# A change to a kernel

A Trainium2 kernel in Tile. Each change is traced through the code before it is run; then its result is given, and at the end why.

## The inputs

From the reference program:

~~~python
kernel_name = 'mk_metaformer_d2_conv_nchw128_0a6681'
~~~

The reference program's inputs, by name, type and shape:

~~~text
x: float32 [2, 128, 64, 64]
L0_conv_b1_offw: float32 [2, 128, 1, 1]
L0_conv_b1_offb: float32 [2]
L0_conv_b1_modw: float32 [1, 128, 1, 1]
L0_conv_b1_modb: float32 [1]
L0_conv_b1_regw: float32 [256, 128, 1, 1]
L0_conv_b1_gng: float32 [256]
L0_conv_b1_gnb: float32 [256]
L0_conv_b2_offw: float32 [2, 128, 1, 1]
L0_conv_b2_offb: float32 [2]
L0_conv_b2_modw: float32 [1, 128, 1, 1]
L0_conv_b2_modb: float32 [1]
L0_conv_b2_regw: float32 [256, 128, 1, 1]
L0_conv_b2_gng: float32 [256]
L0_conv_b2_gnb: float32 [256]
L0_conv_b3_offw: float32 [18, 128, 3, 3]
L0_conv_b3_offb: float32 [18]
L0_conv_b3_modw: float32 [9, 128, 3, 3]
L0_conv_b3_modb: float32 [9]
L0_conv_b3_regw: float32 [256, 128, 3, 3]
L0_conv_b3_gng: float32 [256]
L0_conv_b3_gnb: float32 [256]
L0_conv_b4_offw: float32 [98, 128, 7, 7]
L0_conv_b4_offb: float32 [98]
L0_conv_b4_modw: float32 [49, 128, 7, 7]
L0_conv_b4_modb: float32 [49]
L0_conv_b4_regw: float32 [256, 128, 7, 7]
L0_conv_b4_gng: float32 [256]
L0_conv_b4_gnb: float32 [256]
L0_conv_pool_w: float32 [256, 128, 1, 1]
L0_conv_pool_gng: float32 [256]
L0_conv_pool_gnb: float32 [256]
L0_conv_fuse_w: float32 [128, 1280, 1, 1]
L0_conv_fuse_gng: float32 [128]
L0_conv_fuse_gnb: float32 [128]
L0_ffn_router_w: float32 [128, 8]
L0_ffn_router_b: float32 [8]
L0_ffn_expert_w: float32 [8, 128, 128]
L0_ffn_expert_b: float32 [8, 128]
L1_conv_in_proj_w: float32 [512, 128]
L1_conv_dwconv_w: float32 [512, 1, 5, 5]
L1_conv_conv1d_w: float32 [256, 1, 4]
L1_conv_conv1d_b: float32 [256]
L1_conv_x_proj_w: float32 [40, 256]
L1_conv_dt_proj_w: float32 [256, 8]
L1_conv_dt_proj_b: float32 [256]
L1_conv_A_log: float32 [256, 16]
L1_conv_D: float32 [256]
L1_conv_out_proj_w: float32 [128, 256]
L1_conv_ca_fc1_w: float32 [16, 256]
L1_conv_ca_fc2_w: float32 [256, 16]
L1_conv_sa_conv_w: float32 [1, 2, 7]
L1_ffn_gate_w: float32 [64, 128]
L1_ffn_gate_b: float32 [64]
L1_ffn_weight1: float32 [64, 129, 512]
L1_ffn_weight2: float32 [64, 513, 128]
~~~

## The kernel

This version passes the check below. Parts that the changes do not touch are left out, as marked.

~~~python
import functools
from collections import deque
from contextlib import ExitStack
import concourse.bass as bass
import concourse.tile as tile
from concourse import mybir
from concourse._compat import with_exitstack
F32 = mybir.dt.float32
I32 = mybir.dt.int32
AF = mybir.ActivationFunctionType
ALU = mybir.AluOpType
AX = mybir.AxisListType
PSUM = bass.MemoryType.PSUM
ET = mybir.EngineType
DRAM = bass.MemoryType.DRAM
P = 128
B = 2
C = 128
H = W = 64
N = H * W
NT = N // P
GT = 4
OT = 2
HT = 30
NG = NT // GT
BRANCH = [(1, 0), (1, 0), (3, 1), (7, 3)]
TAPS = [(j, ky, kx, p) for j, (k, p) in enumerate(BRANCH) for ky in range(k) for kx in range(k)]
NTAP = len(TAPS)
FIRST = [0, 1, 2, 11]
NO = 3 * NTAP
RS = 10
TW = H + 3
E0 = 8
E1 = 64
HID = 512
DS = 16
LC = 512
CONV_TAPS = [(ky, kx) for ky in range(7) for kx in range(7)]
RING = [(ky, kx) for ky, kx in CONV_TAPS if 2 <= ky <= 4 and 2 <= kx <= 4 and (ky, kx) != (3, 3)]
OUTER = [(ky, kx) for ky, kx in CONV_TAPS if not (2 <= ky <= 4 and 2 <= kx <= 4)]
LINEAR = (-0.41456760816817084, 0.9999999999999997)
SQUARES = [
# ... lines 43 to 47 left out
class Env:
    def __init__(self, tc, ctx, d):
        self.tc, self.nc, self.d = tc, tc.nc, d
        cp = ctx.enter_context(tc.tile_pool(name="const", bufs=1))
        nc = self.nc
        self.ident = cp.tile([P, P], F32, name="ident")
        nc.sync.dma_start(out=self.ident, in_=d["c_ident"])
        self.gm16 = cp.tile([P, P], F32, name="gm16")
        nc.sync.dma_start(out=self.gm16, in_=d["c_gm16"])
        self.gm8 = cp.tile([P, P], F32, name="gm8")
        nc.sync.dma_start(out=self.gm8, in_=d["c_gm8"])
        self.zero = cp.tile([P, 1024], F32, name="zero")
        nc.vector.memset(self.zero, 0.0)
def rstd_of(nc, out, var, eps):
    nc.vector.tensor_scalar(out, var, eps, None, ALU.add)
    nc.scalar.activation(out, out, AF.Sqrt)
    nc.vector.reciprocal(out, out)
def token_norm_gen(env, pool, tag, src, dst, eps):
    nc = env.nc
    st = pool.tile([P, GT, 6], F32, name=tag + "_st", tag=tag + "_st")
    mv = pool.tile([P, GT, 2], F32, name=tag + "_mv", tag=tag + "_mv")
    rs = pool.tile([P, GT], F32, name=tag + "_rs", tag=tag + "_rs")
# ... lines 70 to 80 left out
def token_norm(*args):
    for _ in token_norm_gen(*args):
        pass
def transpose4(nc, ident, ps, srcs):
    for j, s in enumerate(srcs):
        nc.tensor.transpose(ps[:, j, :], s, ident)
def group_coefs_gen(env, pool, pp, mv, gamma, beta, gm, k, eps, tag):
    nc = env.nc
    new = lambda t: pool.tile([P, k], F32, name=f"{tag}_{t}", tag=f"{tag}_{t}")
    m, v, mg, d, sc, sh = (new(t) for t in ("m", "v", "mg", "d", "sc", "sh"))
    ps = pp.tile([P, 2, k], F32, name=tag + "_ps", tag="m")
    nc.vector.tensor_copy(m, mv[:, :, 0])
    nc.tensor.matmul(ps[:, 0, :], gm, m, start=True, stop=True)
    yield
    nc.vector.tensor_copy(mg, ps[:, 0, :])
    nc.vector.tensor_tensor(d, m, mg, ALU.subtract)
    nc.vector.tensor_tensor(d, d, d, ALU.mult)
    nc.vector.tensor_tensor(d, d, mv[:, :, 1], ALU.add)
    nc.tensor.matmul(ps[:, 1, :], gm, d, start=True, stop=True)
    yield
    nc.vector.tensor_copy(v, ps[:, 1, :])
    rstd_of(nc, v, v, eps)
    yield
# ... lines 104 to 108 left out
    def __init__(self):
        self.todo = deque()
    def add(self, *gens):
        self.todo.extend(gens)
    def step(self):
        while self.todo:
            try:
                next(self.todo[0])
                return
            except StopIteration:
                self.todo.popleft()
    def drain(self):
        while self.todo:
            self.step()
def mixed(gens, n):
    todo, live = deque(gens), deque()
    while todo or live:
        if todo and len(live) < n:
            live.append(todo.popleft())
        gen = live.popleft()
        try:
            next(gen)
            live.append(gen)
            yield
        except StopIteration:
            pass
def together(gens, n):
    for _ in mixed(gens, n):
        pass
class L0Conv:
    def __init__(self, env, ctx, x1):
        tc, nc, d = env.tc, env.nc, env.d
        self.env, self.x1 = env, x1
        pool = lambda name, bufs, **kw: ctx.enter_context(tc.tile_pool(name=name, bufs=bufs, **kw))
        wp = pool("l0w", 1)
        self.dp = pool("l0d", 1, space=DRAM)
        self.gn = wp.tile([P, 2, 10], F32, name="gn")
        self.gnf = wp.tile([P, 2], F32, name="gnf")
        self.stats = [wp.tile([P, 8, NG, 6], F32, name=f"stats{b}") for b in range(B)]
        self.xm = [wp.tile([P, 1], F32, name=f"xm{b}") for b in range(B)]
        self.table = [self.dp.tile([TW * TW, 4 * C], F32, name=f"table{b}", tag=f"table{b}") for b in range(B)]
        self.yd = [self.dp.tile([8, P, N], F32, name=f"yd{b}", tag=f"yd{b}") for b in range(B)]
        self.xp = [self.dp.tile([P, H + 6, W + 6], F32, name=f"xp{b}", tag=f"xp{b}") for b in range(B)]
        self.fd = [self.dp.tile([P, N], F32, name=f"fd{b}", tag=f"fd{b}") for b in range(B)]
        dram = lambda name, shape, dt: self.dp.tile(shape, dt, name=name, tag=name)
# ... lines 154 to 156 left out
    def open_offsets(self, pool):
        wp = pool("l0a", 1)
        self.wcen = wp.tile([P, NO], F32, name="wcen")
        self.wring = wp.tile([P, 8, 174], F32, name="wring")
        self.wout = wp.tile([P, 40, 147], F32, name="wout")
        self.obias = wp.tile([P, NO], F32, name="obias")
        self.base = wp.tile([P, OT, 2 * NTAP], F32, name="base")
        self.ring = wp.tile([P, 7, RS + 1, W], F32, name="ring")
        self.padc = [wp.tile([P, 8, W + 6], F32, name=f"padc{i}") for i in range(2)]
        self.xsum = wp.tile([P, NG], F32, name="xsum")
        self.sp = pool("l0n", 1)
        self.op = pool("l0o", 1)
    def load_weights(self):
        nc, d = self.env.nc, self.env.d
        nc.scalar.dma_start(out=self.wcen, in_=d["wcen"])
        nc.scalar.dma_start(out=self.wring, in_=d["wring"])
        nc.scalar.dma_start(out=self.wout, in_=d["wout"])
        nc.scalar.dma_start(out=self.obias, in_=d["obias"].partition_broadcast(P))
        nc.scalar.dma_start(out=self.base, in_=d["c_base"])
        nc.scalar.dma_start(out=self.gn, in_=d["gn"])
        nc.scalar.dma_start(out=self.gnf, in_=d["gnf"])
        nc.scalar.dma_start(out=self.regw, in_=d["regw"])
# ... lines 179 to 192 left out
    def norm(self, b, pp, tag):
        for g in range(NG):
            yield from self.norm_group(b, g, self.sp, pp, tag)
        yield from self.norm_end(b)
    def norm_group(self, b, g, sp, pp, tag):
# ... lines 198 to 200 left out
        xc = sp.tile([P, 512], F32, name="xc")
        nc.sync.dma_start(out=xc, in_=env.d["x"][b, :, g * 512 : (g + 1) * 512])
        yield
        pt = pp.tile([P, GT, P], F32, name="nrm_pt", tag=tag)
        transpose4(nc, env.ident, pt, [xc[:, j * P : (j + 1) * P] for j in range(GT)])
        xn = sp.tile([P, GT, C], F32, name="xn")
# ... lines 207 to 209 left out
        pb = pp.tile([P, GT, P], F32, name="pad_pt", tag=tag)
# ... lines 211 to 225 left out
    def norm_end(self, b):
        nc = self.env.nc
        xm = self.xm[b]
        nc.vector.tensor_reduce(xm, self.xsum, AX.X, ALU.add)
        nc.vector.tensor_scalar(xm, xm, 1.0 / N, None, ALU.mult)
        self.normed.add(b)
        yield
    def offset_stream(self, runs):
        nc = self.env.nc
        chain = iter(())
        for b, g, dst in runs:
# ... lines 237 to 243 left out
            for k in range(GT):
# ... lines 245 to 255 left out
                if k % OT == 0:
                    raw = self.op.tile([P, OT, NO], F32, name="raw")
                nc.vector.tensor_tensor(raw[:, k % OT, :], self.po, self.obias, ALU.add)
                yield
                if k % OT == OT - 1:
                    for _ in chain:
                        yield
                    o = slice(k - OT + 1, k + 1)
                    store = (b, g, idx, w4) if dst is None and k == GT - 1 else None
                    chain = self.corners(g * GT + k - OT + 1, raw, idx[:, o, :], w4[:, o, :, :], store)
        for _ in chain:
            yield
    def rows(self, b, y0, n):
        stage = self.sp.tile([P, 8, W + 6], F32, name="stage", bufs=1)
        self.env.nc.sync.dma_start(out=stage[:, :n, :], in_=self.xp[b][:, y0 : y0 + n, :])
        return stage
    def to_ring(self, stage, s, n):
        nc = self.env.nc
        for kx in range(7):
            nc.scalar.copy(self.ring[:, kx, s : s + n, :], stage[:, :n, kx : kx + W])
        if s == 0 and n == 2:
            nc.scalar.copy(self.ring[:, :, RS, :], self.ring[:, :, 0, :])
    def products(self, r0):
        nc = self.env.nc
        po = self.po = self.p_f.tile([P, NO], F32, name="po")
        def win(ky, kx):
            s = (r0 + ky) % RS
            return self.ring[:, kx, s : s + 2, :].rearrange("p y x -> p (y x)")
# ... lines 284 to 291 left out
    def corners(self, t0, raw, idx, w4, store):
        nc, sp = self.env.nc, self.op
        yxm = sp.tile([P, 3, OT, NTAP], F32, name="yxm")
        for i, (k, _) in enumerate(BRANCH):
            o, n = 3 * FIRST[i], k * k
            for s in range(3):
# ... lines 298 to 302 left out
                elif s == 1:
                    nc.vector.tensor_tensor(dst, bs, src, ALU.add)
                else:
                    nc.scalar.activation(dst, src, AF.Sigmoid)
            if i % 2:
# ... lines 308 to 311 left out
        ii = sp.tile([P, n], I32, name="ii")
        fl = sp.tile([P, n], F32, name="fl")
        up = sp.tile([P, n], F32, name="up")
        fr = sp.tile([P, n], F32, name="fr")
# ... lines 316 to 326 left out
        wy = sp.tile([P, 2, n], F32, name="wy")
# ... lines 328 to 330 left out
        row = sp.tile([P, n], F32, name="row")
        nc.vector.tensor_scalar(row, fl[:, 0:n], float(TW), float(2 * TW + 2), ALU.mult, ALU.add)
        nc.vector.tensor_tensor(idx.rearrange("p j t -> p (j t)"), row, fl[:, n:], ALU.add)
        yield
        wf = w4.rearrange("p j t q -> p (j t) q")
        for q in range(4):
            wx = (fr if q % 2 else up)[:, n:]
            nc.vector.tensor_tensor(wf[:, :, q], wy[:, q // 2, :], wx, ALU.mult)
            if q % 2:
                yield
        if store:
            b, g, idx, w4 = store
            nc.sync.dma_start(out=self.idxd[b, g], in_=idx)
            nc.sync.dma_start(out=self.w4d[b, g], in_=w4)
        yield
    def new_group(self, pool):
        w4 = pool.tile([P, GT, NTAP, 4], F32, name="w4")
        idx = pool.tile([P, GT, NTAP], I32, name="idx")
        return idx, w4
    def load_group(self, b, g):
        nc = self.env.nc
        idx, w4 = self.new_group(self.ip)
        nc.sync.dma_start(out=idx, in_=self.idxd[b, g])
        nc.sync.dma_start(out=w4, in_=self.w4d[b, g])
        return idx, w4
    def run(self, build, after):
        env, tc, nc = self.env, self.env.tc, self.env.nc
        pools = lambda ctx: lambda name, bufs, **kw: ctx.enter_context(tc.tile_pool(name=name, bufs=bufs, **kw))
        with ExitStack() as ctx:
            pool = pools(ctx)
            self.regw = pool("l0rw", 1).tile([P, NTAP, 256], F32, name="regw")
            self.ip = pool("l0i", 2)
            self.vp = pool("l0v", 4)
            self.stp = pool("l0s", 2)
            first = ctx.enter_context(ExitStack())
            self.open_offsets(pools(first))
            for i in range(2):
                nc.vector.memset(self.padc[i], 0.0)
            self.zero_table(0)
            with (
                tc.tile_pool(name="nrm", bufs=3) as sp,
                tc.tile_pool(name="nrmp", bufs=4, space=PSUM) as pp,
            ):
                together([self.norm_group(0, g, sp, pp, "nrm") for g in range(NG)], 3)
            self.load_weights()
            self.zero_table(1)
            for _ in self.norm_end(0):
                pass
            self.p_w = pool("l0pw", 1, space=PSUM)
            self.p_r = pool("l0pr", 1, space=PSUM)
            self.p_t = pool("l0pt", 1, space=PSUM)
            self.p_o = pool("l0py", 2, space=PSUM)
            psum = ctx.enter_context(ExitStack())
            self.p_m = pools(psum)("l0pm", 1, space=PSUM)
            self.p_f = pools(psum)("l0po", 1, space=PSUM)
            cur = self.new_group(self.ip)
            for _ in self.offset_stream([(0, 0, cur)]):
                pass
            conv, rest = Side(), Side()
            self.late = None
            rest.add(self.norm(1, self.p_m, "misc"), build)
            ahead = {}
            def runs():
                for g in range(1, NG):
                    ahead[g] = self.new_group(self.ip)
                    yield 0, g, ahead[g]
                    yield 1, g - 1, None
                yield 1, NG - 1, None
            conv.add(self.offset_stream(runs()))
            for g in range(NG):
                self.sample(0, g, *cur, conv, rest, 2)
                cur = ahead.get(g + 1)
            conv.drain()
            rest.drain()
            psum.close()
            first.close()
            side = ctx.enter_context(tc.tile_pool(name="l0ps", bufs=2, space=PSUM))
            rest.add(after(0, side))
            cur = self.load_group(1, 0)
            for g in range(NG):
                nxt = self.load_group(1, g + 1) if g + 1 < NG else None
                self.sample(1, g, *cur, conv, rest, 1)
                cur = nxt
            self.late()
            rest.drain()
    def sample(self, b, g, idx, w4, conv, rest, pace):
        env, nc = self.env, self.env.nc
        pw = None
        for br, (k, _) in enumerate(BRANCH):
            for t in range(FIRST[br], FIRST[br] + k * k):
                tw = t % HT
                if tw == 0:
                    pw = self.p_w.tile([P, GT, HT, 4], F32, name="pw")
                    nc.vector.tensor_copy(pw, w4[:, :, t : t + HT, :])
                v = self.vp.tile([P, GT, 4 * C], F32, name="v")
                for j in range(GT):
                    nc.gpsimd.indirect_dma_start(
                        out=v[:, j, :],
                        out_offset=None,
                        in_=self.table[b],
                        in_offset=bass.IndirectOffsetOnAxis(ap=idx[:, j, t : t + 1], axis=0),
                    )
                v4 = v.rearrange("p j (q c) -> p j q c", q=4)
                w = lambda q: pw[:, :, tw, q : q + 2].unsqueeze(3).to_broadcast([P, GT, 2, C])
                low = self.p_r.tile([P, GT, 2, C], F32, name="low")
                up = v4[:, :, 0:2, :]
                nc.vector.tensor_tensor(low, v4[:, :, 2:4, :], w(2), ALU.mult)
                nc.vector.tensor_tensor(up, up, w(0), ALU.mult)
                nc.vector.tensor_tensor(up, up, low, ALU.add)
                conv.step()
                for _ in range(pace):
                    rest.step()
                if self.late:
                    self.late()
                pt = self.p_t.tile([P, GT, P], F32, name="pst")
                for j in range(GT):
                    for q in range(2):
                        nc.tensor.matmul(
                            pt[:, j, :],
                            v4[:, j, q, :],
                            env.ident,
                            is_transpose=True,
                            start=j == 0 and q == 0,
                            stop=j == GT - 1 and q == 1,
                        )
                st = self.stp.tile([P, 512], F32, name="st")
                nc.scalar.copy(st, pt.rearrange("p j t -> p (j t)"))
                self.late = functools.partial(self.product, b, g, br, t, st)
    def product(self, b, g, br, t, st):
        nc = self.env.nc
        first, last = t == FIRST[br], t == FIRST[br] + BRANCH[br][0] ** 2 - 1
        if first:
            self.out = [self.p_o.tile([P, 512], F32, name="out") for _ in range(2)]
        for half in range(2):
            nc.tensor.matmul(
                self.out[half], self.regw[:, t, half * P : (half + 1) * P], st, start=first, stop=last
            )
        if last:
            for half in range(2):
                r = 2 * br + half
                ys = self.stp.tile([P, 512], F32, name="ys")
                nc.scalar.copy(ys, self.out[half])
                nc.vector.bn_stats(self.stats[b][:, r, g, :], ys)
                nc.sync.dma_start(out=self.yd[b][r, :, g * 512 : (g + 1) * 512], in_=ys)
    def finish(self, b, fp, sp, pp, cs):
        env, nc, d = self.env, self.env.nc, self.env.d
        x1, stats, xm = self.x1[b], self.stats[b], self.xm[b]
        ps = lambda shape, name: pp.tile(shape, F32, name=name, tag="m")
        fw = fp.tile([P, 10, C], F32, name="fw")
        pw = fp.tile([P, 256], F32, name="pwl")
        nc.sync.dma_start(out=fw, in_=d["fuse_w"])
        nc.sync.dma_start(out=pw, in_=d["pool_w"])
        mv = fp.tile([P, 10, 2], F32, name="mv")
        for i in range(8):
            nc.vector.bn_aggr(mv[:, i, :], stats[:, i, :, :])
            if i % 4 == 3:
                yield
        nc.vector.memset(mv[:, 8:10, 1], 0.0)
        px = ps([P, 2], "px")
        for half in range(2):
            nc.tensor.matmul(px[:, half : half + 1], pw[:, half * P : (half + 1) * P], xm, start=True, stop=True)
        nc.vector.tensor_copy(mv[:, 8:10, 0], px)
        yield
        coefs = group_coefs_gen(env, fp, pp, mv, self.gn[:, 0, :], self.gn[:, 1, :], env.gm16, 10, 1e-5, "ga")
        sc, sh = yield from coefs
        x5 = fp.tile([P, 2], F32, name="x5")
        nc.vector.tensor_tensor(x5, mv[:, 8:10, 0], sc[:, 8:10], ALU.mult)
        nc.vector.tensor_tensor(x5, x5, sh[:, 8:10], ALU.add)
        nc.vector.tensor_scalar(x5, x5, 0.0, None, ALU.max)
        yield
        pf = ps([P, 1], "pf")
        for half in range(2):
            nc.tensor.matmul(pf, fw[:, 8 + half, :], x5[:, half : half + 1], start=half == 0, stop=half == 1)
        fv = fp.tile([P, 1], F32, name="fv")
        nc.vector.tensor_copy(fv, pf)
        yield
        nk = N // cs
        fst = fp.tile([P, nk, 6], F32, name="fst")
        for g in range(nk):
            cut = slice(g * cs, (g + 1) * cs)
            yc = sp.tile([P, 8, cs], F32, name="yc")
            nc.sync.dma_start(out=yc, in_=self.yd[b][:, :, cut].rearrange("r p t -> p r t"))
            yield
            po = ps([P, cs], "pfo")
            for i in range(10):
                if i >= 2:
                    nc.tensor.matmul(po, fw[:, i - 2, :], yc[:, i - 2, :], start=i == 2, stop=i == 9)
                if i < 8:
                    nc.scalar.activation(
                        yc[:, i, :], yc[:, i, :], AF.Relu, bias=sh[:, i : i + 1], scale=sc[:, i : i + 1]
                    )
                if i % 2:
                    yield
            fa = sp.tile([P, 512], F32, name="fa")
            nc.scalar.activation(fa[:, :cs], po, AF.Identity, bias=fv)
            nc.vector.bn_stats(fst[:, g, :], fa[:, :cs])
            nc.sync.dma_start(out=self.fd[b][:, cut], in_=fa[:, :cs])
        yield
        fmv = fp.tile([P, 1, 2], F32, name="fmv")
        nc.vector.bn_aggr(fmv[:, 0, :], fst)
        coefs = group_coefs_gen(env, fp, pp, fmv, self.gnf[:, 0:1], self.gnf[:, 1:2], env.gm8, 1, 1e-5, "gf")
        sc, sh = yield from coefs
        for g in range(NG):
            cut = slice(g * 512, (g + 1) * 512)
            xc = sp.tile([P, 512], F32, name="xr")
            nc.sync.dma_start(out=xc, in_=d["x"][b, :, cut])
            fa = sp.tile([P, 512], F32, name="fa")
            nc.sync.dma_start(out=fa, in_=self.fd[b][:, cut])
            yield
            nc.scalar.activation(fa, fa, AF.Relu, bias=sh, scale=sc)
            nc.vector.tensor_tensor(xc, fa, xc, ALU.add)
            nc.sync.dma_start(out=x1[:, cut], in_=xc)
            yield
class L0Ffn:
    def __init__(self, env, dp, wp, gp):
        nc, d = env.nc, env.d
        self.env, self.dp, self.gp = env, dp, gp
        self.rw = wp.tile([P, E0], F32, name="rw")
        self.rb = wp.tile([P, E0], F32, name="rb")
        self.ew = wp.tile([P, E0 * C], F32, name="ew")
        self.eb = wp.tile([E0, C], F32, name="eb")
        self.tri = wp.tile([P, E0, E0], F32, name="tri")
        nc.sync.dma_start(out=self.rw, in_=d["router_w"])
        nc.sync.dma_start(out=self.rb, in_=d["router_b"].partition_broadcast(P))
        nc.sync.dma_start(out=self.ew, in_=d["expert_w"])
        nc.sync.dma_start(out=self.eb, in_=d["expert_b"].rearrange("o (e c) -> (o e) c", c=C))
        nc.sync.dma_start(out=self.tri, in_=d["c_tri"].partition_broadcast(P))
    def group(self, b, g, x1, x2, sp, pp):
        env, nc = self.env, self.env.nc
        bank = lambda shape, name: pp.tile(shape, F32, name=name, tag="m")
        xt = sp.tile([P, GT, C], F32, name="xt")
        xc = sp.tile([P, GT, P], F32, name="xc")
        nc.sync.dma_start(out=xc.rearrange("p j t -> p (j t)"), in_=x1[:, g * 512 : (g + 1) * 512])
        yield
# ... lines 565 to 568 left out
        xn = sp.tile([P, GT, C], F32, name="xn")
# ... lines 570 to 572 left out
        xnt = sp.tile([P, GT, P], F32, name="xnt")
# ... lines 574 to 579 left out
        lg = sp.tile([P, GT, E0], F32, name="lg")
        nc.vector.tensor_tensor(lg, pl, self.rb.unsqueeze(1).to_broadcast([P, GT, E0]), ALU.add)
        s1 = sp.tile([P, GT], F32, name="s1")
# ... lines 583 to 591 left out
        gt = sp.tile(big, F32, name="gt")
        eq = sp.tile(big, F32, name="eq")
# ... lines 594 to 598 left out
        rank = sp.tile([P, GT, E0], F32, name="rank")
        nc.vector.tensor_reduce(rank, gt, AX.X, ALU.add)
        yield
        gate = sp.tile([P, GT, E0], F32, name="gate")
# ... lines 603 to 610 left out
        gtr = sp.tile([E0, GT, P], F32, name="gtr")
        nc.scalar.copy(gtr, pg)
        gd = self.dp.tile([E0, 512], F32, name=f"gd{b}_{g}", tag=f"gd{b}_{g}")
        nc.sync.dma_start(out=gd, in_=gtr.rearrange("e j t -> e (j t)"))
        gb = sp.tile([P, E0, 512], F32, name="gb")
# ... lines 616 to 639 left out
PH, PW = 8, 6
KP = (PH + 4) * (PW + 4)
NI, NJ = H // PH, (W + PW - 1) // PW
NPATCH = NI * NJ
NPOS = PH * PW
CG = 64
TB = 1
BCB = 6
def view(ap, offset, dims):
    return bass.AP(ap.tensor, ap.offset + offset, [list(ap.ap[0])] + [list(x) for x in dims])
# ... lines 650 to 668 left out
class L1Conv:
    def __init__(self, env, dp, wp, x2, x3):
        nc, d = env.nc, env.d
        self.env, self.dp, self.x2, self.x3 = env, dp, x2, x3
        self.pos = dp.tile([512 // CG, KP, NPOS, CG], F32, name="pos")
        def load(name, shape, src=None):
            t = wp.tile(shape, F32, name="w_" + name)
            nc.sync.dma_start(out=t, in_=d[name] if src is None else src)
            return t
        self.wp = wp
# ... lines 679 to 684 left out
        self.fc1 = wp.tile([CG, 4, 16], F32, name="fc1")
# ... lines 686 to 689 left out
        self.sqb = wp.tile([P, len(SQUARES)], F32, name="sqb")
        for i, (_, t, _) in enumerate(SQUARES):
# ... lines 692 to 694 left out
        self.xsd = [self.dp.tile([256, 3 + N], F32, name=f"xsd{b}", tag=f"xsd{b}") for b in range(B)]
        self.zsd = [self.dp.tile([256, N], F32, name=f"zsd{b}", tag=f"zsd{b}") for b in range(B)]
        self.att = [self.dp.tile([2, N + 6], F32, name=f"att{b}", tag=f"att{b}") for b in range(B)]
        self.sad = [self.dp.tile([1, N], F32, name=f"sad{b}", tag=f"sad{b}") for b in range(B)]
        self.w1 = [wp.tile([P, 2, 4], F32, name=f"w1_{b}") for b in range(B)]
# ... lines 700 to 705 left out
    def convs(self, b, sp, pp, both):
        env, nc, d = self.env, self.env.nc, self.env.d
        bank = lambda shape, name: pp.tile(shape, F32, name=name, tag="m")
        count = [0]
        def evict(out, in_):
            count[0] += 1
            if both and count[0] % 2:
                nc.vector.tensor_copy(out, in_)
            else:
                nc.scalar.copy(out, in_)
        ipw = sp.tile([P, 512], F32, name="ipw", bufs=1)
        nc.sync.dma_start(out=ipw, in_=d["in_proj_w"])
        hs = sp.tile([P, NJ, H + 4, PW + 4], F32, name="hs", bufs=1)
# ... lines 719 to 725 left out
        amp = sp.tile([CG, 4, 2], F32, name="amp", bufs=1)
        zst = sp.tile([NPATCH, 2, 4, NPOS], F32, name="zst", bufs=1)
        for o in range(512 // CG):
            tm = sp.tile([KP, NPOS, CG], F32, name="tm", bufs=TB)
            nc.sync.dma_start(out=tm, in_=self.pos[o])
            X = sp.tile([KP, CG, NPATCH], F32, name="X", bufs=1)
            for p0 in range(0, NPATCH, 8):
                ps = bank([KP, 8, CG], "ps1")
                for k in range(8):
                    i, j = divmod(p0 + k, NJ)
                    nc.tensor.matmul(
                        ps[:, k, :],
                        hs[:, j, PH * i : PH * i + PH + 4, :].rearrange("p y x -> p (y x)"),
                        ipw[:, o * CG : (o + 1) * CG],
                        start=True,
                        stop=True,
                    )
                evict(X[:, :, p0 : p0 + 8], ps.rearrange("p k c -> p c k"))
                yield
            yield
            Y = sp.tile([NPATCH, NPOS, CG], F32, name="Y", bufs=1)
            for c0 in range(0, CG, 8):
                ps = bank([NPATCH, 8, NPOS], "ps2")
                for c in range(8):
                    nc.tensor.matmul(
                        ps[:, c, :], X[:, c0 + c, :], tm[:, :, c0 + c], start=True, stop=True
                    )
                evict(Y[:, :, c0 : c0 + 8], ps.rearrange("p c s -> p s c"))
                yield
            yield
            x_half = o < 4
            if x_half:
                st = sp.tile([CG, 2, PH], F32, name="st8", bufs=1)
            for py in range(PH):
                img = sp.tile([CG, NI, W], F32, name="img", tag="io", bufs=3)
                for x0, nx in ((0, 4), (4, 2)):
                    ps = bank([CG, nx, NPATCH], "ps3")
                    for x in range(nx):
                        nc.tensor.transpose(ps[:, x, :], Y[:, py * PW + x0 + x, :], env.ident[:NPATCH, :NPATCH])
                    nj = NJ if x0 + nx <= W - PW * (NJ - 1) else NJ - 1
                    evict(
                        view(img, x0, [(W, NI), (PW, nj), (1, nx)]),
                        ps.rearrange("p x (i j) -> p i j x", j=NJ)[:, :, 0:nj, :],
                    )
                ch = slice((o % 4) * CG, (o % 4 + 1) * CG)
                to = self.xsd[b][ch, 3:] if x_half else self.zsd[b][ch, :]
                nc.sync.dma_start(
                    out=to.rearrange("c (i y x) -> c y i x", y=PH, x=W)[:, py, :, :], in_=img
# ... lines 774 to 779 left out
            if x_half:
                nc.vector.tensor_reduce(amp[:, o, 0:1], st[:, 0, :], AX.X, ALU.add)
                nc.vector.tensor_reduce(amp[:, o, 1:2], st[:, 1, :], AX.X, ALU.max)
                nc.vector.tensor_scalar(amp[:, o, 0:1], amp[:, o, 0:1], 1.0 / N, None, ALU.mult)
            else:
                nc.vector.tensor_reduce(zst[:, 0, o - 4, :], Y, AX.X, ALU.add)
                yield
# ... lines 787 to 791 left out
    def strips(self, b, g, hs, sp, bank, evict):
        env, nc = self.env, self.env.nc
        hn = sp.tile([P, GT, C], F32, name="hn", tag="io", bufs=3)
# ... lines 795 to 808 left out
    def channel_attention(self, b, amp, sp, bank):
        nc = self.env.nc
        one = lambda shape, name: sp.tile(shape, F32, name=name, bufs=1)
# ... lines 812 to 826 left out
    def position_attention(self, b, zst, sp, bank):
        nc = self.env.nc
        zz = sp.tile([NPATCH, 2, NPOS], F32, name="zz", bufs=1)
# ... lines 830 to 844 left out
        for g in range(NG):
            row = sp.tile([1, 512], F32, name="row", tag="io", bufs=3)
            sh = sp.tile([14, 512], F32, name="sh14", tag="io", bufs=3)
# ... lines 848 to 851 left out
                )
            pa = bank([1, 512], "pa")
            nc.tensor.matmul(pa, self.saw, sh, start=True, stop=True)
            nc.scalar.activation(row, pa, AF.Sigmoid)
            nc.sync.dma_start(out=self.sad[b][:, g * 512 : (g + 1) * 512], in_=row)
            yield
    def prepare(self, b, k, sp, pp, res):
        env, nc = self.env, self.env.nc
        l0 = k * LC
        bank = lambda shape, name: pp.tile(shape, F32, name=name, tag="m")
        wk = lambda name: sp.tile([P, 2, LC], F32, name=name, tag="wk", bufs=4)
        xc = sp.tile([P, 2, LC + 3], F32, name="xc", bufs=1)
        nc.sync.dma_start(
            out=xc, in_=self.xsd[b].rearrange("(h p) l -> p h l", p=P)[:, :, l0 : l0 + LC + 3]
        )
        zz = sp.tile([P, 2, LC], F32, name="zc")
        nc.sync.dma_start(out=zz, in_=self.zsd[b].rearrange("(h p) l -> p h l", p=P)[:, :, l0 : l0 + LC])
        xr = sp.tile([P, GT, C], F32, name="xr")
        nc.sync.dma_start(out=xr, in_=self.x2[b][:, k * GT : (k + 1) * GT, :])
        sa = sp.tile([P, LC], F32, name="sab", bufs=1)
        nc.sync.dma_start(out=sa, in_=self.sad[b][0, l0 : l0 + LC].partition_broadcast(P))
        yield
        xs = sp.tile([P, 2, LC], F32, name="xs")
        for half in range(2):
            u = xs[:, half, :]
            nc.scalar.activation(
                u, xc[:, half, 0:LC], AF.Identity, scale=self.w1[b][:, half, 0:1], bias=self.c1b[:, half : half + 1]
            )
            yield
            for t in range(1, 4):
                nc.vector.scalar_tensor_tensor(
                    u, xc[:, half, t : t + LC], self.w1[b][:, half, t : t + 1], u, ALU.mult, ALU.add
                )
                if t % 2:
                    yield
        nc.gpsimd.tensor_tensor(zz, zz, sa.unsqueeze(1).to_broadcast([P, 2, LC]), ALU.mult)
        yield
        yield
        s1, s2 = wk("sg1"), wk("sg2")
        nc.scalar.activation(s1, xs, AF.Sigmoid)
        nc.scalar.activation(s2, zz, AF.Sigmoid)
        yield
        nc.gpsimd.tensor_tensor(xs, xs, s1, ALU.mult)
        yield
        nc.gpsimd.tensor_tensor(zz, zz, s2, ALU.mult)
        yield
        px = bank([40, LC], "px")
        for half in range(2):
            nc.tensor.matmul(px, self.xpw[:, half, :], xs[:, half, :], start=half == 0, stop=half == 1)
        xd = sp.tile([40, LC], F32, name="xd", bufs=1)
        nc.scalar.copy(xd, px)
        bc = self.dp.tile([DS, 2, LC], F32, name=f"bc{b}_{k}", tag=f"bc{b}_{k}")
        for s in range(2):
            nc.sync.dma_start(out=bc[:, s, :], in_=xd[8 + s * DS : 8 + (s + 1) * DS, :])
        res.update(bc=bc)
        yield
        v = wk("v")
        for half in range(2):
            pd = bank([P, LC], "pd")
            nc.tensor.matmul(pd, self.dtw[:, half * P : (half + 1) * P], xd[0:8, :], start=True, stop=True)
            nc.scalar.activation(v[:, half, :], pd, AF.Identity, bias=self.dtb[:, half : half + 1])
            yield
        e, q = wk("e"), wk("q")
        nc.scalar.activation(e, v, AF.Abs)
        nc.scalar.activation(e, e, AF.Exp, scale=-1.0)
        yield
        nc.vector.tensor_scalar(q, e, LINEAR[0], LINEAR[1], ALU.mult, ALU.add)
        nc.vector.tensor_tensor(q, q, e, ALU.mult)
        for i, (sc, _, add) in enumerate(SQUARES):
            t = wk("t")
            nc.scalar.activation(t, e, AF.Square, bias=self.sqb[:, i : i + 1], scale=sc)
            nc.vector.scalar_tensor_tensor(q, t, add, q, ALU.add, ALU.mult)
            yield
        dl = sp.tile([P, 2, LC], F32, name="delta")
        nc.vector.scalar_tensor_tensor(dl, v, 0.0, q, ALU.max, ALU.add)
        yield
        du = sp.tile([P, 2, LC], F32, name="du")
        nc.gpsimd.tensor_tensor(du, dl, xs, ALU.mult)
        res.update(xs=xs, zz=zz, dl=dl, du=du, xr=xr)
        yield
    def scan(self, b, sp, ps, pp, nxt, rest, pace):
        env, nc = self.env, self.env.nc
        state = sp.tile([P, 2, DS], F32, name="state", bufs=1)
        nc.vector.memset(state, 0.0)
        gen, res = nxt(b, 0)
        for _ in gen:
            pass
        NK = N // LC
        units = [(k, n, half) for k in range(NK) for n in range(DS) for half in range(2)]
        pieces, das, bcb, tail = {0: res}, {}, {}, iter(())
        def decay(u):
            if u < len(units):
                k, n, half = units[u]
                das[u] = ps.tile([P, LC], F32, name="da")
                dl = pieces[k]["dl"][:, half, :]
                nc.scalar.activation(das[u], dl, AF.Exp, scale=self.A[:, half, n : n + 1])
        def fetch(i):
            k, n = divmod(i, DS)
            if k < NK and i not in bcb:
                bcb[i] = sp.tile([P, 2, LC], F32, name="bcb", bufs=BCB)
                nc.sync.dma_start(out=bcb[i], in_=pieces[k]["bc"][n].partition_broadcast(P))
        for i in range(BCB - 2):
            fetch(i)
        decay(0)
        decay(1)
        side = Side()
        for u, (k, n, half) in enumerate(units):
            now, i = pieces[k], u // 2
            if n == 0 and half == 0:
                gen, res = nxt(b, k + 1)
                pieces[k + 1] = res
                side.add(tail, gen)
                py = [ps.tile([P, LC], F32, name=f"py{h}", tag=f"py{h}", bufs=1) for h in range(2)]
            if half == 0:
                fetch(i + BCB - 2)
            bc = bcb[i]
            db = sp.tile([P, LC], F32, name="db")
            nc.gpsimd.tensor_tensor(db, now["du"][:, half, :], bc[:, 0, :], ALU.mult)
            s = ps.tile([P, LC], F32, name="s")
            nc.vector.tensor_tensor_scan(s, das.pop(u), db, state[:, half, n : n + 1], ALU.mult, ALU.add)
            if n == DS - 2:
                side.drain()
            decay(u + 2)
            nc.scalar.copy(state[:, half, n : n + 1], s[:, LC - 1 : LC])
            sc = sp.tile([P, LC], F32, name="sc")
            nc.vector.tensor_tensor(sc, s, bc[:, 1, :], ALU.mult)
            nc.tensor.matmul(py[half], env.ident, sc, start=n == 0, stop=n == DS - 1)
            side.step()
            for _ in range(pace):
                rest.step()
            if n == DS - 1 and half == 1:
                xs, zz = now["xs"], now["zz"]
                for h in range(2):
                    y = xs[:, h, :]
                    nc.vector.scalar_tensor_tensor(y, y, self.D[:, h : h + 1], py[h], ALU.mult, ALU.add)
                nc.gpsimd.tensor_tensor(xs, xs, zz, ALU.mult)
                tail = self.project(b, k, xs, now["xr"], pp)
        for _ in tail:
            pass
    def project(self, b, k, ys, xr, pp):
        nc = self.env.nc
        yield
        po = pp.tile([P, GT, P], F32, name="po", tag="m")
        for j in range(GT):
            for half in range(2):
                nc.tensor.matmul(
                    po[:, j, :],
                    ys[:, half, j * P : (j + 1) * P],
                    self.ow[:, half, :],
                    start=half == 0,
                    stop=half == 1,
                )
        yield
        nc.vector.tensor_tensor(xr, xr, po, ALU.add)
        nc.sync.dma_start(out=self.x3[b][:, k * GT : (k + 1) * GT, :], in_=xr)
        yield
    def run(self, after):
        tc = self.env.tc
        def nxt(b, k):
            res = {}
            if k == N // LC:
                return iter(()), res
            return self.prepare(b, k, self.sp, self.pp, res), res
        with (
            tc.tile_pool(name="scs", bufs=2) as sp,
            tc.tile_pool(name="scp", bufs=2, space=PSUM) as ps,
            tc.tile_pool(name="scm", bufs=2, space=PSUM) as pp,
        ):
            self.sp, self.pp = sp, pp
            self.dtw = sp.tile([8, 256], F32, name="dtw", bufs=1)
            self.ow = sp.tile([P, 2, P], F32, name="ow", bufs=1)
            self.env.nc.sync.dma_start(out=self.dtw, in_=self.env.d["dt_proj_w"])
            self.env.nc.sync.dma_start(out=self.ow, in_=self.env.d["out_proj_w"])
            rest = Side()
            rest.add(after(pp))
            self.scan(0, sp, ps, pp, nxt, rest, 2)
            rest.drain()
            self.scan(1, sp, ps, pp, nxt, rest, 0)
def l1_ffn(env, x3, out):
    tc, nc, d = env.tc, env.nc, env.d
    with ExitStack() as ctx:
        wp = ctx.enter_context(tc.tile_pool(name="f1w", bufs=1))
        G = wp.tile([P, N], F32, name="G")
        x3, x3d = [wp.tile([P, NT, C], F32, name=f"x3{b}") for b in range(B)], x3
        for g in range(NG):
            for b in range(B):
                cut = slice(g * GT, (g + 1) * GT)
                nc.sync.dma_start(out=x3[b][:, cut, :], in_=x3d[b][:, cut, :])
        xn = [wp.tile([P, NT, C], F32, name=f"xn{b}") for b in range(B)]
        pooled = wp.tile([P, B, E1], F32, name="pooled")
        w1b = wp.tile([E1, HID], F32, name="w1b")
        nc.scalar.dma_start(out=w1b, in_=d["weight1"][:, C, :])
        w2b = wp.tile([P, C], F32, name="w2b")
        for b in range(B):
            nc.scalar.dma_start(out=w2b[b * E1 : (b + 1) * E1, :], in_=d["weight2"][:, HID, :])
        with (
            tc.tile_pool(name="f1r", bufs=1) as rp,
            tc.tile_pool(name="f1s", bufs=2) as sp,
            tc.tile_pool(name="f1p", bufs=2, space=PSUM) as pp,
            tc.tile_pool(name="f1q", bufs=1, space=PSUM) as pq,
        ):
            gw = rp.tile([P, B, B, E1], F32, name="gw")
            nc.vector.memset(gw, 0.0)
            for b in range(B):
                nc.sync.dma_start(out=gw[:, b, b, :], in_=d["gate_w"])
            gb = rp.tile([P, 1], F32, name="gb")
            for b in range(B):
                nc.sync.dma_start(out=gb[b * E1 : (b + 1) * E1, :], in_=d["gate_b"])
            lg = rp.tile([P, N], F32, name="lg")
            for g in range(NG):
                pl = pp.tile([P, 512], F32, name="pl")
                for b in range(B):
                    dst = xn[b][:, g * GT : (g + 1) * GT, :]
                    token_norm(env, sp, "n3", x3[b][:, g * GT : (g + 1) * GT, :], dst, 1e-5)
                    pb = pp.tile([P, GT, P], F32, name="pb")
                    transpose4(nc, env.ident, pb, [dst[:, j, :] for j in range(GT)])
                    xnt = sp.tile([P, 512], F32, name="xnt")
                    nc.scalar.copy(xnt, pb.rearrange("p j t -> p (j t)"))
                    nc.tensor.matmul(
                        pl, gw[:, b, :, :].rearrange("p k e -> p (k e)"), xnt, start=b == 0, stop=b == B - 1
                    )
                nc.scalar.activation(lg[:, g * 512 : (g + 1) * 512], pl, AF.Identity, bias=gb)
            m8 = rp.tile([P, 8], F32, name="m8")
            s1 = rp.tile([P, 1], F32, name="s1")
            nc.vector.tensor_reduce(s1, lg, AX.X, ALU.max)
            nc.vector.tensor_scalar(lg, lg, s1, None, ALU.subtract)
            nc.scalar.activation(lg, lg, AF.Exp)
            nc.vector.tensor_reduce(s1, lg, AX.X, ALU.add)
            nc.vector.reciprocal(s1, s1)
            nc.vector.tensor_scalar(lg, lg, s1, None, ALU.mult)
            nc.vector.max(out=m8, in_=lg)
            nc.vector.match_replace(out=G, in_to_replace=m8, in_values=lg, imm_value=0.0)
            nc.vector.tensor_tensor(G, lg, G, ALU.subtract)
            pd = [pq.tile([P, E1], F32, name=f"pd{b}") for b in range(B)]
            for g in range(NG):
                pt = pp.tile([P, GT, P], F32, name="pgt", tag="pb")
                transpose4(nc, env.ident, pt, [G[:, (g * GT + j) * P : (g * GT + j + 1) * P] for j in range(GT)])
                gt = sp.tile([P, GT, P], F32, name="gt")
                nc.scalar.copy(gt, pt)
                for j in range(GT):
                    t = g * GT + j
                    for b in range(B):
                        nc.tensor.matmul(
                            pd[b], xn[b][:, t, :], gt[:, j, b * E1 : (b + 1) * E1], start=t == 0, stop=t == NT - 1
                        )
            for b in range(B):
                nc.vector.tensor_copy(pooled[:, b, :], pd[b])
        EC = 4
        NHC = HID // P
        ob = [wp.tile([P, P], F32, name=f"ob{b}") for b in range(B)]
        with (
            tc.tile_pool(name="f1h", bufs=1) as hp,
            tc.tile_pool(name="f1e", bufs=3) as ep,
            tc.tile_pool(name="f1hp", bufs=1, space=PSUM) as pp,
        ):
            pb = pp.tile([P, NHC, E1], F32, name="pb1")
            for hc in range(NHC):
                nc.tensor.transpose(pb[:, hc, :], w1b[:, hc * P : (hc + 1) * P], env.ident[:E1, :E1])
            hb = hp.tile([P, NHC, E1], F32, name="hb")
            nc.scalar.copy(hb, pb)
            ph = pp.tile([P, E1, NHC, B], F32, name="ph")
            for e0 in range(0, E1, EC):
                w1 = ep.tile([P, EC, HID], F32, name="w1")
# ... lines 1115 to 1124 left out
            hs = hp.tile([P, E1, NHC, B], F32, name="hs")
# ... lines 1126 to 1129 left out
            po = pp.tile([P, B, E1], F32, name="po")
            for e0 in range(0, E1, EC):
                w2 = ep.tile([P, EC, NHC, C], F32, name="w2")
# ... lines 1133 to 1145 left out
            ot = hp.tile([P, B * E1], F32, name="ot")
            nc.vector.tensor_copy(ot, po.rearrange("p b e -> p (b e)"))
            pq = pp.tile([P, P], F32, name="pq")
# ... lines 1149 to 1153 left out
        with (
            tc.tile_pool(name="f1o", bufs=3) as sp,
            tc.tile_pool(name="f1op", bufs=4, space=PSUM) as pp,
        ):
            for b in range(B):
                for g in range(NG):
                    px = pp.tile([P, GT, P], F32, name="px")
# ... lines 1161 to 1166 left out
                    so = sp.tile([P, 512], F32, name="so")
# ... lines 1168 to 1170 left out
def metaformer_kernel(ctx: ExitStack, tc: tile.TileContext, d: dict, out: bass.AP):
    env = Env(tc, ctx, d)
    dp = ctx.enter_context(tc.tile_pool(name="x", bufs=1, space=DRAM))
    tile_d = lambda shape, name: [dp.tile(shape, F32, name=f"{name}{b}", tag=f"{name}{b}") for b in range(B)]
    x1 = tile_d([P, N], "x1_")
    x2, x3 = tile_d([P, NT, C], "x2_"), tile_d([P, NT, C], "x3_")
    keep = ctx.enter_context(tc.tile_pool(name="keep", bufs=1))
    with tc.manual_schedule(engines={ET.PE, ET.DVE, ET.Activation, ET.Pool, ET.SP}), ExitStack() as l0:
        mixer = L1Conv(env, dp, keep, x2, x3)
        def after(b, pp):
            first = b == 0
            with tc.tile_pool(name=f"fin{b}", bufs=1) as sp:
                yield from conv.finish(b, sp, sp, pp, 256)
            with tc.tile_pool(name=f"f0w{b}", bufs=1) as wp, tc.tile_pool(name=f"f0s{b}", bufs=2) as sp:
                ffn = L0Ffn(env, dp, wp, 0 if first else E0 // 2)
                yield from mixed([ffn.group(b, g, x1[b], x2[b], sp, pp) for g in range(NG)], 2)
            with tc.tile_pool(name=f"cv{b}", bufs=2) as sp:
                yield from mixer.convs(b, sp, pp, False)
        conv = L0Conv(env, l0, x1)
        conv.run(position_matrices(env, mixer.pos), after)
        mixer.run(functools.partial(after, 1))
    l1_ffn(env, x3, out)
# ... lines 1193 to 1197 left out
    for j, (k, _) in enumerate(BRANCH):
# ... lines 1199 to 1246 left out
    for t, (_, ky, kx, pad) in enumerate(TAPS):
# ... lines 1248 to 1252 left out
def kernel(**inputs):
# ... lines 1254 to 1259 left out
    d = {
        k[3:]: nc.dram_tensor(k, v.shape, _mybir.dt.from_np(v.dtype), kind="ExternalInput").ap()
        for k, v in arrays.items()
    }
    out = nc.dram_tensor("out_dram", (B, C, N), F32, kind="ExternalOutput").ap()
# ... lines 1265 to 1269 left out
~~~

## The check

Each version is built for the chip and then run in the instruction-level simulator with its race detector on. The run must end, and the outputs must be finite and agree with the reference within bounds. A version can fail by a data race, a semaphore race, a deadlock, NaN or inf, wrong values, a read of memory that it has not written, or a refusal by the build. The simulator fills memory that was never written with NaN and refuses most reads of bytes that still belong to an earlier tile. Tile gives a tile its slot at its first write; tiles of one tag take their slots in the order in which the code first writes them, while other ready work may be reordered; a deadlock over slots is found when the kernel is built. The race detector takes semaphore waits and drains, with what follows from them, as order. Queue order serves between TensorE's matmuls and transposes, except in the row-tile case below; on another engine it does not order a compute instruction's write after an earlier compute instruction's read, whatever the distance. It also counts as data races, when nothing orders them, two engines on one PSUM bank and 32-partition quadrant, reads included; two matmuls from different row tiles of one tiling mode into one bank and quadrant; and two Pool instructions in which different Q7 cores both read or both write the same 16 partitions, the cores being counted from each operand's start partition. A wait on an engine's compute instruction covers its earlier compute instructions. Most reads of SBUF or PSUM bytes last written under another tensor's name are refused, padding included.

## Change 1, to the kernel above

~~~diff
--- before.py
+++ after.py
@@ -409,7 +409,7 @@
             cur = self.load_group(1, 0)
             for g in range(NG):
                 nxt = self.load_group(1, g + 1) if g + 1 < NG else None
-                self.sample(1, g, *cur, conv, rest, 1)
+                self.sample(1, g, *cur, conv, rest, 2 if g < 2 else 1)
                 cur = nxt
             self.late()
             rest.drain()
@@ -929,7 +929,7 @@
         nc.gpsimd.tensor_tensor(du, dl, xs, ALU.mult)
         res.update(xs=xs, zz=zz, dl=dl, du=du, xr=xr)
         yield
-    def scan(self, b, sp, ps, pp, nxt, rest, pace):
+    def scan(self, b, sp, ps, pp, nxt, rest):
         env, nc = self.env, self.env.nc
         state = sp.tile([P, 2, DS], F32, name="state", bufs=1)
         nc.vector.memset(state, 0.0)
@@ -977,7 +977,7 @@
             nc.vector.tensor_tensor(sc, s, bc[:, 1, :], ALU.mult)
             nc.tensor.matmul(py[half], env.ident, sc, start=n == 0, stop=n == DS - 1)
             side.step()
-            for _ in range(pace):
+            for _ in range(3 if k < 2 else 2):
                 rest.step()
             if n == DS - 1 and half == 1:
                 xs, zz = now["xs"], now["zz"]
@@ -1024,9 +1024,9 @@
             self.env.nc.sync.dma_start(out=self.ow, in_=self.env.d["out_proj_w"])
             rest = Side()
             rest.add(after(pp))
-            self.scan(0, sp, ps, pp, nxt, rest, 2)
+            self.scan(0, sp, ps, pp, nxt, rest)
             rest.drain()
-            self.scan(1, sp, ps, pp, nxt, rest, 0)
+            self.scan(1, sp, ps, pp, nxt, rest)
 def l1_ffn(env, x3, out):
     tc, nc, d = env.tc, env.nc, env.d
     with ExitStack() as ctx:
~~~

### Trace

1. Hunks in order.
 - `L0Conv.run`, batch-1 loop: `pace` goes from 1 to `2 if g < 2 else 1`. This moves the instructions of `after(0, side)` (PSUM pool `l0ps`, tag "m"; pools `fin0`, `f0w0`, `f0s0`, `cv0`) relative to `sample`; they read `stats[0]`, `yd[0]`, `xm[0]`.
 - `scan` signature: `pace` removed.
 - `scan` body: `rest.step()` runs 3 times for `k < 2`, else 2. This affects sharing of PSUM tag "m" in `scm`, bufs=2.
 - `mixer.run`: both calls lose the last argument.

2. Names and arguments. `scan` has `k` from `for u, (k, n, half) in enumerate(units)`, so `range(3 if k < 2 else 2)` is defined. Both calls pass six arguments to six parameters. In `L0Conv.run`, `g` is the loop variable. These close.

3. Second scan. `rest.drain()` runs before `self.scan(1, ...)`, and nothing is added after it. `Side.step` loops on `while self.todo`, which is empty, so the 2 or 3 steps per unit emit nothing. Closed by `rest.drain()`.

4. First scan. There are 8 × 32 = 256 units, formerly 512 steps, now 64·3 + 192·2 = 576. Could three live tiles of tag "m" arise with two slots? `project` holds `po` over one yield; `finish` holds at most one ("pfo", or the coefficient tile) over yields. `prepare` reads `px` and each `pd` before its next yield. In the printed `finish` phase, `po` of `project` plus one `finish` tile makes two, which fits. For the FFN groups, `group` is partly left out, so its holding across yields is not judged. Nothing printed fails here.

5. Does the first scan order `stats[1]` correctly? `L0Conv.run` ends with `self.late()` then `rest.drain()`, and `mixer.run` follows, so the last batch-1 product is emitted before `after(1)` starts. Closed by `self.late()`.

6. The same question for batch 0: is the last batch-0 product emitted before `after(0)` reads its output? At the end of `sample(0, 7, ...)` the final trip has br = 3, t = 11 + 49 − 1 = 59, and sets `self.late = functools.partial(self.product, b, g, br, t, st)`. Then come `conv.drain()`, `rest.drain()`, `psum.close()`, `first.close()`, `rest.add(after(0, side))` and `load_group`. None calls `self.late`. The product (0, 7, 3, 59) is still pending on entry to `sample(1, 0, ...)`.

7. First trip of `sample(1, 0)` by hand, t = 0: gathers, three vector operations, `conv.step()` (empty), then `for _ in range(pace): rest.step()`, and only then `if self.late: self.late()`.
 - Old pace 1: one step enters `finish(0)`, allocates and loads `fw` and `pw`, runs `bn_aggr(mv[:, i, :], stats[:, i, :, :])` for i = 0..3, and yields at `if i % 4 == 3`. Then `late` runs `product`, which is `last`, so r = 6 and 7 get `bn_stats(self.stats[0][:, r, 7, :], ys)`. The next trip's step reads i = 4..7, complete.
 - New pace 2: the second step runs `bn_aggr` for i = 4..7 in the same trip, before `late`. For i = 6 and 7 it reads `stats[0][:, 6:8, 0:8, :]`; entries g = 0..6 are written, g = 7 is not.

8. Can scheduling save it? Dependencies are recorded against accesses already traced; the writer comes after the reader in the code, so it becomes a write after a read. The `manual_schedule` block also names `ET.DVE`, and both operations are on VectorE. The reader therefore goes first on every schedule.

9. Were those bytes written by anyone else? `stats` is `wp.tile([P, 8, NG, 6], F32, name=f"stats{b}")` in pool `l0w`, bufs=1, a separate tile per batch. Printed writers are only the `bn_stats` in `product`, and each (b, r, g) is written once. Lines 154 to 156 of `__init__` are left out; no printed line initialises it. The bytes for r = 6, 7 and g = 7, 6 floats each, are unwritten when aggregated. `yd[0]` at r = 6, 7, columns 3584..4095, is also written by that product, but its reader in `finish` comes at chunks g = 14, 15, far later, so that part is safe. `xm[0]` is written in `norm_end(0)` before sampling.

10. Could a later trip show another such miss? For t = 1 onward, pending products belong to batch 1, and `finish(0)` reads only batch 0. The `l0ps` pool is used only by `rest`, since `sample` uses `p_w`, `p_r`, `p_t` and `p_o`. Nothing further.

11. Weighing. The certain fault is `bn_aggr` of rows 6 and 7 reading the last group's statistics before the pending product has written them. The memory holds the fill value, so the unwritten read is met first; NaN in the group coefficients would only be its consequence. Forecast: failure by a read of never-written memory in `finish(0)`.

Verdict before the run: it reads memory that it has not written, or goes out of bounds (chance of passing: 3 in 100).

### Result

The version read memory that it had not written, or went out of bounds.

~~~text
RuntimeError: Attempt to read data for sbuf tensor stats0_137 (id: 24) accessed memory that's partially uninitialized
~~~

## Trying a fix

Step 7 found this fault: `stats0_137` is `stats[0]`, whose rows 6 and 7 lack group 7, hence "partially uninitialized". Id 24 and suffix 137 are only labels. Step 6 names the pending product that a repair must emit before `after(0, side)` is stepped, at either pace.

~~~diff
--- before.py
+++ after.py
@@ -406,4 +406,6 @@
             first.close()
             side = ctx.enter_context(tc.tile_pool(name="l0ps", bufs=2, space=PSUM))
+            self.late()
+            self.late = None
             rest.add(after(0, side))
             cur = self.load_group(1, 0)
~~~

The last batch-0 product now writes `stats[0]` and `yd[0]` before `finish` is entered, and `None` keeps it from running twice. Its pools `l0py`, `l0s` and `l0rw` are still open, so no space is added. The remaining risk is the altered interleaving: in the first scan, three steps per unit may meet `po` held by `project` with FFN tiles of tag "m" in two slots, partly in left-out lines. A pass is more likely. Chance of passing: 85 in 100.

The patched version passed the check.

The pass confirms that emitting the pending product first cures the fault; no chip ran it. The words "at either pace" ask too much: with pace 1 only rows 0 to 3 were read before `self.late()`, and the kernel passed. With pace 2 the product is due before the second step of `after(0, side)`, since the first reads only those rows. The patch gives up deferring that one product behind the first batch-1 gathers and keeps both pace changes. Another place is `sample`, with the `if self.late` lines above the `rest.step()` loop; this was not run. The scan's pace was not tested alone.

## Why change 1 failed

The rule is the check's refusal of unwritten memory; the order comes from the code, where a deferred callback writes what a side generator reads. Before the change, the single step per trip protected these lines: `self.late()` stood between the first `yield` of `finish` and its second. A chip would be harmed too (not run): the aggregate would take leftover SBUF bytes, giving wrong normalisation coefficients.

The trace in hindsight. The forecast was right: steps 6 and 7 decided it, step 6 by showing that nothing flushes the pending product (0, 7, 3, 59), step 7 by counting two steps before `if self.late`. Recounted: 11 + 49 − 1 = 59, columns 3584 to 4095 and 64·3 + 192·2 = 576 all hold. Step 9 rested on left-out lines of `__init__` for the absence of an initial write, which the message settles. Step 4 left the FFN groups' PSUM holding open; the patched version has the same scan pace and passed the check.

To carry over. When a change raises how many steps a side generator takes per trip, or moves those steps or the callback, find every producer deferred in a pending callback, and count which generator step first reads its output before the callback is called.
